# A change to a kernel

A Trainium2 kernel in raw Bass. Each change is traced through the code before it is run; then its result is given, and at the end why.

## The inputs

From the reference program:

~~~python
kernel_name = 'mk_conv_preact_d2_conv_nhwc512_r4_a4fb91'
~~~

The reference program's inputs, by name, type and shape:

~~~text
x: float32 [8, 56, 56, 128]
L0_conv_W_u: float32 [256, 128]
L0_conv_b_u: float32 [256]
L0_conv_W_v: float32 [256, 128]
L0_conv_b_v: float32 [256]
L0_conv_W_o: float32 [128, 256]
L0_conv_b_o: float32 [128]
L0_conv_rpe_in_w: float32 [128, 2]
L0_conv_rpe_in_b: float32 [128]
L0_conv_rpe_h_w: float32 [3, 128, 128]
L0_conv_rpe_h_b: float32 [3, 128]
L0_conv_rpe_out_w: float32 [256, 128]
L0_conv_rpe_out_b: float32 [256]
L1_conv_Wq: float32 [128, 128]
L1_conv_Wk: float32 [128, 128]
L1_conv_Wv: float32 [128, 128]
L1_conv_conv_w: float32 [128, 128, 1, 1]
L1_conv_proj_w: float32 [128, 128]
L1_conv_proj_b: float32 [128]
~~~

## The kernel

This version passes the check below. Parts that the changes do not touch are left out, as marked.

~~~python
from contextlib import ExitStack
import concourse.bass as bass
from concourse import mybir
BATCH, SIDE, CH = 8, 56, 128
TOK = SIDE * SIDE
EXP = 2 * CH
GROUP_CH = 4
TAPS = 2 * SIDE - 1
NFFT = 2 * SIDE
NF = NFFT // 2 + 1
HEADS, HD = 8, 16
TT = 112
TPC = 4
COLS = TT * TPC
NCH = TOK // COLS
RC = 4 * TAPS
NRC = TAPS * NFFT // RC
CC = 8
NCC = EXP // CC
PADW = 64
HK = 96
QKM = 2 * HD + 1
# ... lines 23 to 27 left out
def bcast(ap, axis, n):
    shape = list(ap.shape)
    shape.insert(axis, n)
    return ap.unsqueeze(axis).to_broadcast(shape)
def strided(ap, at, dims):
    return bass.AP(ap.tensor, ap.offset + at, [list(ap.ap[0])] + [list(d) for d in dims])
class Net:
    pass
def scratch(nc, t):
    def dram(name, shape):
        return nc.dram_tensor(name, shape, F32, kind="Internal").ap()
    t.XR = dram("x_rms", (BATCH, CH, TOK))
    t.V = dram("conv_in", (BATCH, SIDE, EXP, PADW))
    t.S = dram("shortcut", (BATCH, CH, TOK))
    t.G = dram("taps", (EXP, TAPS, NFFT))
    t.Y = dram("conv_out", (BATCH, EXP, TOK))
    t.X1 = dram("x_mid", (BATCH, CH, TOK))
    t.XN = dram("x_mid_normed", (BATCH, CH, TOK))
# ... lines 46 to 48 left out
WU, WV, WO, RH, RO, WQ, WK, WVV, PW = 0, 2, 4, 6, 9, 11, 12, 13, 14
def load_weights(nc, t, k):
    with ExitStack() as ctx:
        raw = ctx.enter_context(nc.sbuf_tensor("w_raw", [128, WEIGHT_TILES, 128], F32))
        ps = [ctx.enter_context(nc.psum_tensor(f"w_ps{n}", [128, 512], F32)) for n in range(4)]
# ... lines 54 to 59 left out
        rows = [
# ... lines 61 to 63 left out
            (RH, 3, t.L0_conv_rpe_h_w.rearrange("a p c -> p a c")),
            (RO, 2, t.L0_conv_rpe_out_w.rearrange("(a p) c -> p a c", p=128)),
# ... lines 66 to 68 left out
        biases = [
# ... lines 70 to 72 left out
            (5, 3, t.L0_conv_rpe_h_b.rearrange("a p -> p a")),
            (8, 2, t.L0_conv_rpe_out_b.rearrange("(a p) -> p a", p=128)),
        ]
        consts_in = [(k.ident[:], t.c_ident), (k.avg[:], t.c_avg), (k.fwd_h[:], t.c_fwd_h),
                     (k.fwd_w[:], t.c_fwd_w), (k.tap_p[:], t.c_tap_p), (k.tap_q[:], t.c_tap_q),
                     (k.inv_w[:], t.c_inv_w), (k.inv_h[:], t.c_inv_h), (k.same4[:], t.c_same4), (k.same8[:], t.c_same8),
                     (k.rpe_in[0:2, :], t.L0_conv_rpe_in_w.rearrange("o i -> i o")),
                     (k.rpe_in[2:3, :], t.L0_conv_rpe_in_b.rearrange("(a o) -> a o", a=1)),
                     (k.proj_b[:], t.L1_conv_proj_b.rearrange("(a o) -> a o", a=1).to_broadcast([128, CH]))]
        @block.sync
        def _(sp):
            for at, n, src in rows:
                dst = raw[:, at:at + n, :] if n > 1 else raw[:, at, :]
                sp.dma_start(dst, src).then_inc(loaded, 16)
        @block.scalar
        def _(act):
            for at, n, src in biases:
                act.dma_start(k.bias[:, at:at + n], src, allow_slow_non_contiguous=True).then_inc(consts, 16)
            for dst, src in consts_in:
                act.dma_start(dst, src, allow_slow_non_contiguous=True).then_inc(consts, 16)
            act.wait_ge(consts, 16 * (len(biases) + len(consts_in)))
            act.wait_ge(loaded, 16 * len(rows))
        @block.vector
        def _(dve):
            dve.memset(k.ones[:], 1.0).then_inc(filled, 1)
# ... lines 98 to 104 left out
            dve.tensor_scalar(k.w[:, WVV, :].rearrange("p (d h) -> p d h", h=HEADS), ps[3][:, 128:256].rearrange("p (h d) -> p d h", h=HEADS),
                              2.0, None, ALU.mult).then_inc(copied, 1)
# ... lines 107 to 109 left out
        def _(pe):
            pe.wait_ge(loaded, 16 * len(rows))
            pe.wait_ge(consts, 16 * (len(biases) + len(consts_in)))
            for n in range(4):
                lo, hi = 4 * n, min(4 * n + 4, WEIGHT_TILES)
                for m in range(lo, hi):
                    last = pe.transpose(ps[n][:, 128 * (m - lo):128 * (m - lo) + 128], raw[:, m, :], k.ident[:])
                last.then_inc(turned, 1)
class GroupStats:
    def __init__(self, ctx, nc, name):
        def sb(n, shape):
            return ctx.enter_context(nc.sbuf_tensor(f"{name}_{n}", shape, F32))
        def sem(n):
            return ctx.enter_context(nc.semaphore(f"{name}_{n}"))
# ... lines 124 to 130 left out
        self.scale = sb("scale", [128, 1])
        self.shift = sb("shift", [128, 1])
        self.ps = ctx.enter_context(nc.psum_tensor(f"{name}_ps", [128, 512], F32))
# ... lines 134 to 137 left out
    def on_vector(self, dve, b):
        dve.wait_ge(self.s_parts, (b + 1) * NCH)
        dve.sem_inc(self.s_seen, 1)
# ... lines 141 to 146 left out
        dve.tensor_tensor(self.dev2[:], self.dev[:], self.dev[:], ALU.mult).then_inc(self.s_dev2, 1)
        dve.wait_ge(self.s_dev_ps, b + 1)
        dve.tensor_tensor(self.var[:], self.ps[:, 2:3], self.gm[:, 1:2], ALU.add).then_inc(self.s_var, 1)
        dve.wait_ge(self.s_var, b + 1)
        dve.tensor_scalar(self.var[:], self.var[:], 1e-5, None, ALU.add).then_inc(self.s_var_eps, 1)
        dve.wait_ge(self.s_std, b + 1)
        dve.reciprocal(self.scale[:], self.std[:]).then_inc(self.s_scale, 1)
        dve.wait_ge(self.s_scale, b + 1)
        dve.tensor_scalar(self.shift[:], self.gm[:, 0:1], self.scale[:, 0:1], -1.0, ALU.mult, ALU.mult).then_inc(self.s_shift, 1)
# ... lines 156 to 161 left out
    def on_scalar(self, act, b):
        act.wait_ge(self.s_var_eps, b + 1)
        act.activation(self.std[:], self.var[:], ACT.Sqrt).then_inc(self.s_std, 1)
def project_in(nc, t, k):
    with ExitStack() as ctx:
        def sb(n, shape):
            return ctx.enter_context(nc.sbuf_tensor(n, shape, F32))
        def psum(n):
            return ctx.enter_context(nc.psum_tensor(n, [128, 512], F32))
        def sem(n):
            return ctx.enter_context(nc.semaphore(n))
        x_in = [sb(f"x_in{n}", [TT, NCH * TPC, CH]) for n in range(2)]
        xT, xg, xr, short = ([sb(f"{n}{m}", [128, TOK]) for m in range(2)] for n in ("xT", "xg", "xr", "short"))
        sq = [sb(f"x_sq{n}", [128, COLS]) for n in range(2)]
        rt, rt_eps, rinv = sb("rt", [TT, NCH * TPC]), sb("rt_eps", [TT, NCH * TPC]), sb("rinv", [TT, NCH * TPC])
# ... lines 177 to 179 left out
        ps_ss = psum("ps_sumsq")
        ps_t, ps_bc, ps_v = ([psum(f"{n}{m}") for m in range(2)] for n in ("ps_turn", "ps_bcast", "ps_v"))
# ... lines 182 to 188 left out
        def cols(c):
            return slice(c * COLS, (c + 1) * COLS)
        def images(eng, body):
# ... lines 192 to 195 left out
            with eng.Fori(0, BATCH // 2 - 1) as i:
# ... lines 197 to 201 left out
        def _(sp):
            with sp.Fori(0, BATCH // 2) as i:
                for a in range(2):
                    b = i * 2 + a
                    sp.wait_ge(x_turned, b * NCH + NCH)
                    src = t.x_rows[bass.ds(b * TOK, TOK), :]
                    sp.dma_start(x_in[a][:], src.rearrange("(a p) c -> p a c", p=TT)).then_inc(x_loaded[a], 16)
# ... lines 209 to 213 left out
        def _(pe):
            pe.sem_inc(x_turned, 2 * NCH)
            pe.sem_inc(ss_ready, 2)
            def body(b, a, turn, norm, project):
                if turn:
                    pe.wait_ge(x_loaded[a], (b + 2 - a) * 8 + 16)
                for c in range(NCH + 1):
                    if c < NCH and project:
                        pe.wait_ge(rinv_ready, b + 1)
                        for m in range(TPC):
                            last = pe.transpose(ps_bc[c % 2][:, m * TT:(m + 1) * TT], rinv[:, c * TPC + m:c * TPC + m + 1].to_broadcast([TT, 128]),
                                                k.ident[0:TT, 0:TT])
                        last.then_inc(bc_ready, 1)
                    if c < NCH and turn:
                        pe.wait_ge(x_copied, (b + 2) * NCH + c + 1)
                        for m in range(TPC):
                            last = pe.transpose(ps_t[(a * NCH + c) % 2][:, m * TT:(m + 1) * TT], x_in[a][:, c * TPC + m, :], k.ident[0:TT, 0:TT])
                        last.then_inc(x_turned, 1)
                    if c and norm:
                        pe.wait_ge(sq_ready, (b + 1) * NCH + c)
                        for m in range(TPC):
                            last = pe.matmul(ps_ss[0:TT, (c - 1) * TPC + m:(c - 1) * TPC + m + 1], sq[(c - 1) % 2][:, m * TT:(m + 1) * TT], k.ones[:, 0:1],
                                             start=True, stop=True)
                        last.then_inc(ss_ready, 1)
# ... lines 238 to 246 left out
        def _(act):
            act.sem_inc(x_copied, 2)
            act.sem_inc(v_ready, 2)
            for n in range(2):
                act.sem_inc(v_stored[n], 32)
                act.sem_inc(xr_stored[n], 16)
                act.sem_inc(short_stored[n], 16)
            act.wait_ge(v_cleared, 2)
            def body(b, a, turn, norm, project):
                def silu(c):
                    n = (a * NCH + c) % 2
                    act.wait_ge(v_stored[n], (b - a) * (NCH * 16) + ((a * NCH + c) // 2 + 1) * 32)
                    for h in range(2):
                        act.wait_ge(v_ps_ready, (b * NCH + c) * 2 + h + 1)
                        act.activation(v_sb[n][:, h, :, 0:SIDE], ps_v[h][:, 0:COLS].rearrange("p (r w) -> p r w", w=SIDE), ACT.Silu,
                                       bias=k.bias[:, 2 + h:3 + h]).then_inc(v_ready, 1)
                def store(c):
                    n = (a * NCH + c) % 2
                    act.wait_ge(v_ready, (b * NCH + c) * 2 + 4)
                    for h in range(2):
                        dst = t.V[bass.ds(b, 1), c * ROWS:(c + 1) * ROWS, h * 128:(h + 1) * 128, :]
                        act.dma_start(dst.rearrange("b r c w -> c (b r) w"), v_sb[n][:, h]).then_inc(v_stored[n], 16)
                if turn:
                    act.wait_ge(copies_read, b + 3)
                for c in range(NCH + 2):
                    if c > 1 and project:
                        silu(c - 2)
                    if c < NCH and turn:
                        act.wait_ge(x_turned, (b + 4) * NCH + c + 1)
                        act.activation(xT[a][:, cols(c)], ps_t[(a * NCH + c) % 2][:, 0:COLS], ACT.Copy).then_inc(x_copied, 1)
                    if c < NCH and norm:
                        act.wait_ge(xg_ready, (b + 1) * NCH + c + 1)
                        act.wait_ge(ss_ready, (b + 1) * NCH + c + 1)
                        act.activation(sq[c % 2][:], xg[1 - a][:, cols(c)], ACT.Square).then_inc(sq_ready, 1)
                    if c > 1 and project:
                        store(c - 2)
                if turn:
                    gs.on_scalar(act, b + 2)
                if norm:
                    act.wait_ge(ss_ready, (b + 2) * NCH + 2)
                    act.activation(rt[:], ps_ss[0:TT, 0:NCH * TPC], ACT.Sqrt, scale=1.0 / CH).then_inc(rt_ready, 1)
                    act.wait_ge(short_ready, (b + 2) * NCH)
                    act.dma_start(t.S[bass.ds(b + 1, 1)].rearrange("b p t -> (b p) t"), short[1 - a][:]).then_inc(short_stored[1 - a], 16)
                if project:
                    act.wait_ge(xr_ready, b * NCH + NCH + 1)
                    act.dma_start(t.XR[bass.ds(b, 1)].rearrange("b p t -> (b p) t"), xr[a][:]).then_inc(xr_stored[a], 16)
            images(act, body)
            for n in range(2):
                act.wait_ge(xr_stored[n], 16 * (BATCH // 2 + 1))
                act.wait_ge(short_stored[n], 16 * (BATCH // 2 + 1))
                act.wait_ge(v_stored[n], 32 * (BATCH * NCH // 2 + 1))
        @block.vector
        def _(dve):
            dve.sem_inc(copies_read, 2)
            dve.sem_inc(xr_ready, 1)
            def body(b, a, turn, norm, project):
                if norm:
                    dve.wait_ge(short_stored[1 - a], (b - a) * 8 + 16 + 16 * a)
                    if project:
                        dve.wait_ge(xr_ready, b * NCH + 1)
                if project:
                    dve.wait_ge(xr_stored[a], (b - a) * 8 + 16)
                for c in range(NCH + 1):
                    if c and project:
                        dve.wait_ge(bc_ready, b * NCH + c)
                        dve.tensor_tensor(xr[a][:, cols(c - 1)], xg[a][:, cols(c - 1)], ps_bc[(c - 1) % 2][:, 0:COLS], ALU.mult).then_inc(xr_ready, 1)
                    if c < NCH and norm:
                        dve.tensor_scalar(xg[1 - a][:, cols(c)], xT[1 - a][:, cols(c)], gs.scale[:, 0:1], gs.shift[:, 0:1], ALU.mult, ALU.add)\
                           .then_inc(xg_ready, 1)
                    if c and turn:
                        dve.wait_ge(x_copied, (b + 2) * NCH + c + 2)
                        dve.bn_stats(gs.parts[:, c - 1, :], xT[a][:, cols(c - 1)]).then_inc(gs.s_parts, 1)
                    if c < NCH and norm:
                        dve.wait_ge(xg_ready, (b + 1) * NCH + c + 1)
                        dve.scalar_tensor_tensor(out=short[1 - a][:, cols(c)], in0=xT[1 - a][:, cols(c)], scalar=k.bias[:, 4:5],
                                                 in1=xg[1 - a][:, cols(c)], op0=ALU.add, op1=ALU.add).then_inc(short_ready, 1)
                if norm:
                    dve.wait_ge(short_ready, (b + 2) * NCH)
                    dve.sem_inc(copies_read, 1)
                if turn:
                    gs.on_vector(dve, b + 2)
                if norm:
                    dve.wait_ge(rt_ready, b + 2)
                    dve.tensor_scalar(rt_eps[:], rt[:], 1e-8, None, ALU.add).then_inc(eps_ready, 1)
                    dve.wait_ge(eps_ready, b + 2)
                    dve.reciprocal(rinv[:], rt_eps[:]).then_inc(rinv_ready, 1)
                    dve.wait_ge(rinv_ready, b + 2)
            images(dve, body)
def make_taps(nc, t, k):
    with ExitStack() as ctx:
        def sb(n, shape):
            return ctx.enter_context(nc.sbuf_tensor(n, shape, F32))
        def psum(n):
            return ctx.enter_context(nc.psum_tensor(n, [128, 512], F32))
        def sem(n):
            return ctx.enter_context(nc.semaphore(n))
# ... lines 343 to 480 stand in the diff
        def sb(n, shape):
            return ctx.enter_context(nc.sbuf_tensor(n, shape, F32))
        def psum(n):
            return ctx.enter_context(nc.psum_tensor(n, [128, 512], F32))
        def sem(n):
            return ctx.enter_context(nc.semaphore(n))
        g_in = sb("g_in", [TAPS, CC, TAPS])
        g_half = sb("g_half", [TAPS, 2, CC, NF])
        spec = [sb(f"spec{n}", [NFFT, 2, PC]) for n in range(2)]
        v_in = [sb(f"v_in{n}", [HK, CC * PADW]) for n in range(2)]
        x_half = [sb(f"x_half{n}", [120, CC // 2, 2, NF]) for n in range(2)]
        terms = sb("terms", [NFFT, 4, PC])
        prod = [sb(f"prod{n}", [NFFT, 2, PC]) for n in range(2)]
        q_half = sb("q_half", [2 * NF, CC // 2, 2, SIDE])
        y_sb = [sb(f"y_sb{n}", [2 * SIDE, CC // 2, SIDE]) for n in range(2)]
        ps_g, ps_x, ps_q, ps_y = psum("ps_g"), psum("ps_x"), psum("ps_q"), psum("ps_y")
        ps_z = [[psum(f"ps_z{m}{n}") for n in range(2)] for m in range(2)]
        cleared = sem("bufs_cleared")
        g_loaded, g_ps, g_read, spec_read = sem("g_loaded"), sem("g_ps"), sem("g_read"), sem("spec_read")
        v_loaded = [sem(f"v_loaded{n}") for n in range(2)]
        x_ps, x_half_r, z_ps, terms_r, prod_r, q_ps, q_r = (sem(n) for n in ("x_ps", "x_half_r", "z_ps", "terms_r", "prod_r", "q_ps", "q_r"))
        y_ps, y_r = sem("y_ps"), sem("y_r")
        y_stored = [sem(f"y_stored{n}") for n in range(2)]
        block = ctx.enter_context(nc.Block())
        def chunks(eng, body):
            with eng.Fori(0, NCC // 2 - 1) as i:
                for a in range(2):
                    body(i * 2 + a, a)
            for a in range(2):
                body(NCC - 2 + a, a)
        def inside(c, b=0):
            return not isinstance(c, int) or c * BATCH + b < NCC * BATCH
        @block.sync
        def _(sp):
            def load_taps(c):
                sp.dma_start(g_in[:], t.G[bass.ds(c * CC, CC), :, 0:TAPS].rearrange("c p q -> p c q")).then_inc(g_loaded, 16)
            load_taps(0)
            sp.wait_ge(cleared, 2)
            def body(c, a):
                for b in range(BATCH):
                    sp.wait_ge(x_ps, c * BATCH + b + 1)
                    sp.dma_start(v_in[b % 2][0:SIDE, :], t.V[b, :, bass.ds(c * CC, CC), :].rearrange("h c w -> h (c w)")).then_inc(v_loaded[b % 2], 16)
                    if b == 2 and inside(c + 1):
                        sp.wait_ge(g_ps, c * 4 + 2)
                        load_taps(c + 1)
            chunks(sp, body)
        @block.gpsimd
        def _(pool):
            for n in range(2):
# ... lines 530 to 533 left out
        def _(pe):
            pe.sem_inc(x_ps, 2)
            def taps(c, part):
                if not isinstance(c, int) or c or part:
# ... lines 538 to 540 left out
                if part < 2:
                    for x in range(4):
                        last = pe.matmul(ps_g[0:TAPS, x * 2 * NF:(x + 1) * 2 * NF], g_in[:, 4 * part + x, :], k.tap_p[:], start=True, stop=True)
                else:
                    for ri in range(2):
                        last = pe.matmul(ps_g[0:NFFT, 0:PC], k.tap_q[:, 2 * (part - 2) + ri, :],
                                         g_half[:, ri].rearrange("p c f -> p (c f)"), start=(ri == 0), stop=(ri == 1))
                last.then_inc(g_ps, 1)
            def image_h(n, b):
                pe.wait_ge(v_loaded[b % 2], (n - b) * 8 + (b // 2 + 1) * 16)
                pe.wait_ge(x_half_r, n + 1)
                for c in range(CC // 2):
                    last = pe.matmul(ps_x[0:120, c * 2 * NF:(c + 1) * 2 * NF], v_in[b % 2][:, c * 2 * PADW:c * 2 * PADW + 120], k.fwd_h[:],
                                     start=True, stop=True)
                last.then_inc(x_ps, 1)
            def image_w(n, b):
                pe.wait_ge(x_half_r, n + 2)
                pe.wait_ge(terms_r, n + 1)
                for x in range(2):
                    last = pe.matmul(ps_z[b % 2][x][0:NFFT, 0:PC], k.fwd_w[:, x, :], x_half[b % 2][:].rearrange("p c a f -> p (c a f)"), start=True, stop=True)
                last.then_inc(z_ps, 1)
            def back_w(n, b):
                pe.wait_ge(prod_r, n * 2 + 4)
                for c in range(CC // 2):
                    for x in range(2):
                        last = pe.matmul(ps_q[0:2 * NF, c * NFFT:(c + 1) * NFFT], prod[b % 2][:, x, c * 2 * NF:(c + 1) * 2 * NF],
                                         k.inv_w[:, x, :], start=(x == 0), stop=(x == 1))
                last.then_inc(q_ps, 1)
            def back_h(n):
                pe.wait_ge(q_r, n + 1)
                pe.wait_ge(y_r, n + 1)
                for x in range(2):
                    last = pe.matmul(ps_y[0:2 * SIDE, 0:CC // 2 * SIDE], k.inv_h[:, x, :], q_half[:, :, x, :],
                                     start=(x == 0), stop=(x == 1))
                last.then_inc(y_ps, 1)
            for part in range(4):
                taps(0, part)
# ... lines 578 to 582 left out
            def body(c, a):
                for b in range(BATCH):
# ... lines 585 to 591 left out
                    if b < 4 and inside(c + 1):
                        taps(c + 1, b)
            chunks(pe, body)
        @block.scalar
        def _(act):
            act.sem_inc(x_half_r, 1)
            for n in range(2):
                act.sem_inc(y_stored[n], 32)
            def copy_x(n, b):
                act.wait_ge(x_ps, n + 3)
                for a, lo in ((0, 0), (1, 64)):
                    for x, to in ((0, 0), (1, 64)):
                        src = ps_x[lo:lo + SIDE, 0:PC].rearrange("p (c x f) -> p c x f", x=2, f=NF)[:, :, x]
                        last = act.activation(x_half[b % 2][to:to + SIDE, :, a], src, ACT.Copy)
                last.then_inc(x_half_r, 1)
            def copy_taps(c, a, part):
                act.wait_ge(g_ps, c * 4 + part + 1)
                if part < 2:
                    act.activation(g_half[:, :, 4 * part:4 * part + 4, :].rearrange("p r c f -> p c r f"),
                                   ps_g[0:TAPS, 0:PC].rearrange("p (c r f) -> p c r f", r=2, f=NF), ACT.Copy).then_inc(g_read, 1)
# ... lines 612 to 614 left out
            def store(c, b):
                act.wait_ge(y_r, c * BATCH + b + 2)
                dst = t.Y[b, bass.ds(c * CC, CC), :].rearrange("(c a) (h w) -> a h c w", a=2, w=SIDE)
                for x in range(2):
                    act.dma_start(dst[x], y_sb[b % 2][x * SIDE:(x + 1) * SIDE]).then_inc(y_stored[b % 2], 16)
# ... lines 620 to 624 left out
            def body(c, a):
                for b in range(BATCH):
# ... lines 627 to 633 left out
                    if b:
                        store(c, b - 1)
                store(c, BATCH - 1)
# ... lines 637 to 640 left out
        def _(dve):
            dve.sem_inc(y_r, 1)
            dve.sem_inc(terms_r, 2)
            dve.sem_inc(spec_read, 2)
            dve.sem_inc(prod_r, 2)
            def multiply(n, b, a):
                dve.wait_ge(z_ps, n + 1)
                dve.wait_ge(prod_r, n * 2 + 2)
                for x, s, z in ((0, 0, 0), (1, 1, 1), (2, 0, 1), (3, 1, 0)):
                    last = dve.tensor_tensor(terms[:, x, :], spec[a][:, s, :], ps_z[b % 2][z][0:NFFT, 0:PC], ALU.mult)
                last.then_inc(terms_r, 1)
                dve.wait_ge(terms_r, n + 3)
                dve.tensor_tensor(prod[b % 2][:, 0, :], terms[:, 0, :], terms[:, 1, :], ALU.subtract).then_inc(prod_r, 1)
                dve.tensor_tensor(prod[b % 2][:, 1, :], terms[:, 2, :], terms[:, 3, :], ALU.add).then_inc(prod_r, 1)
# ... lines 655 to 660 left out
            def body(c, a):
                for b in range(BATCH):
# ... lines 663 to 665 left out
                    elif inside(c + 1):
                        dve.sem_inc(spec_read, 1)
# ... lines 668 to 671 left out
def project_out(nc, t, k):
    with ExitStack() as ctx:
        def sb(n, shape):
            return ctx.enter_context(nc.sbuf_tensor(n, shape, F32))
        def psum(n):
            return ctx.enter_context(nc.psum_tensor(n, [128, 512], F32))
        def sem(n):
            return ctx.enter_context(nc.semaphore(n))
# ... lines 680 to 688 left out
        ps_u = [psum(f"ps_u{n}") for n in range(4)]
        ps = [psum(f"ps_wo{n}") for n in range(2)]
# ... lines 691 to 696 left out
        def images(eng, body):
            with eng.Fori(0, BATCH // 2 - 1) as i:
# ... lines 699 to 702 left out
        def cols(c):
            return slice(c * COLS, (c + 1) * COLS)
        def inside(n):
            return not isinstance(n, int) or n < N
        @block.sync
        def _(sp):
            def load(b, a):
                for x, (lo, hi) in enumerate(PARTS):
                    at, part = slice(lo * COLS, hi * COLS), loaded[a * len(PARTS) + x]
                    sp.wait_ge(x1_ready, b * NCH + hi)
                    for dst, src in ((xr[a][:, at], t.XR[bass.ds(b, 1), :, at]), (s[a][:, at], t.S[bass.ds(b, 1), :, at])):
                        sp.dma_start(dst, src.rearrange("b p t -> (b p) t")).then_inc(part, 16)
                    sp.dma_start(y[a][:, :, at], t.Y[bass.ds(b, 1)].rearrange("b (a p) t -> p (b a) t", p=128)[:, :, at]).then_inc(part, 16)
            def store(b, a):
                sp.wait_ge(x1_ready, b * NCH + 3 * NCH)
                sp.dma_start(t.X1[bass.ds(b, 1)].rearrange("b p t -> (b p) t"), x1[a][:]).then_inc(x1_stored[a], 16)
                sp.wait_ge(xn_ready, b * 4 + 12)
                sp.dma_start(t.XN[bass.ds(b, 1)].rearrange("b p t -> (b p) t"), xn[:]).then_inc(xn_stored, 16)
            for a in range(2):
                load(a, a)
            with sp.Fori(1, BATCH // 2) as i:
                for a in range(2):
                    load(i * 2 + a, a)
                    store(i * 2 + a - 2, a)
            for a in range(2):
                store(BATCH - 2 + a, a)
        @block.tensor
        def _(pe):
# ... lines 731 to 738 left out
            def body(b, a):
                for c in range(NCH):
# ... lines 741 to 743 left out
                    for h in range(2):
                        last = pe.matmul(ps[m][:, 0:COLS], k.w[:, WO + h, :], z[m][:, h, :], start=(h == 0), stop=(h == 1))
                    last.then_inc(o_ps, 1)
# ... lines 747 to 753 left out
        def _(dve):
            dve.sem_inc(x1_ready, 2 * NCH)
            dve.sem_inc(z_ready, 2)
            def gated(b, at):
                n = b * NCH + at
                dve.wait_ge(u_ready, n * 2 + 6)
                dve.tensor_tensor(z[at % 2][:], u[at % 2][:], y[at // NCH % 2][:, :, cols(at % NCH)], ALU.mult).then_inc(z_ready, 1)
            def body(b, a):
                dve.wait_ge(x1_stored[a], (b - a) * 8 + 16)
                dve.wait_ge(xn_ready, b * 4 + 4)
                for c in range(NCH):
# ... lines 765 to 768 left out
                    dve.tensor_tensor(x1[a][:, cols(c)], s[a][:, cols(c)], ps[m][:, 0:COLS], ALU.add).then_inc(x1_ready, 1)
# ... lines 770 to 776 left out
        def _(pool):
            def body(b, a):
                pool.wait_ge(gs.s_shift, b + 1)
                pool.wait_ge(xn_stored, (b + 1) * 16)
                pool.sem_inc(norm_seen, 1)
                for m in range(4):
                    at = slice(m * TOK // 4, (m + 1) * TOK // 4)
                    pool.tensor_scalar(xn[:, at], x1[a][:, at], gs.scale[:, 0:1], gs.shift[:, 0:1], ALU.mult, ALU.add).then_inc(xn_ready, 1)
            images(pool, body)
        @block.scalar
        def _(act):
            act.sem_inc(u_ready, 4)
            act.sem_inc(xn_ready, 8)
            act.sem_inc(xn_stored, 16)
            for m in range(2):
                act.sem_inc(x1_stored[m], 16)
            def silu(b, at):
                n, m = b * NCH + at, at % 2
                for h in range(2):
                    act.wait_ge(u_ps, n * 2 + h + 1)
                    act.wait_ge(z_ready, n + 1)
                    act.activation(u[m][:, h, :], ps_u[2 * m + h][:, 0:COLS], ACT.Silu, bias=k.bias[:, h:h + 1]).then_inc(u_ready, 1)
# ... lines 799 to 809 left out
def attend(nc, t, k):
    TB, BPB, GB, GU = 112, 4, 28, 14
    NB = BATCH * TOK // (TB * BPB)
    NU = 2 * NB
    UPI = NU // BATCH
    AHEAD = 3
    NIN = 3
    RPI = TOK // 16
    RH = RPI // 2
    with ExitStack() as ctx:
        def sb(n, shape):
            return ctx.enter_context(nc.sbuf_tensor(n, shape, F32))
        def psum(n, shape=(128, 512)):
            return ctx.enter_context(nc.psum_tensor(n, list(shape), F32))
        def sem(n):
            return ctx.enter_context(nc.semaphore(n))
        xn = [sb(f"xn_in{m}", [128, BPB * TB]) for m in range(3)]
        qkv = [sb(f"qkv{m}", [TB, BPB, 3 * CH]) for m in range(2)]
        sq = [sb(f"sq{m}", [TB, 2, 3 * CH]) for m in range(2)]
        nsq, nsc, nrm, rn = ([sb(f"{n}{m}", [TB, BPB, 24]) for m in range(2)] for n in ("nsq", "nsq_c", "nrm", "rnorm"))
        st_v = [sb(f"st_v{m}", [TB, BPB, CH]) for m in range(2)]
# ... lines 831 to 844 left out
        res = [sb(f"res{m}", [RH, 4, CH]) for m in range(4)]
        ps_a, ps_m, ps_o, ps_f = (psum(n) for n in ("ps_qkv", "ps_mix", "ps_o", "ps_fin"))
        ps_s, ps_l = psum("ps_s", (128, 2, 512)), psum("ps_l", (128, 2, 512))
# ... lines 848 to 863 left out
        ROUNDS = (BATCH) * UPI + 3 + 8
# ... lines 865 to 867 left out
        def _(sp):
            def load_xn(n):
                if n >= 3:
                    sp.wait_ge(qkv_ps, (n - 2) * BPB)
                b, c = n // NCH, n % NCH
                sp.dma_start(xn[n % 3][:], t.XN[b, :, c * BPB * TB:(c + 1) * BPB * TB]).then_inc(xn_loaded[n % 3], 16)
            def turn(n):
                sp.wait_ge(st_r, n + 1)
                at = slice(n * BPB * TB, (n + 1) * BPB * TB)
                sp.dma_start(t.VT[at].rearrange("(j p) x -> p j x", p=TB), st_v[n % 2][:]).then_inc(st_stored[n % 2], 16)
                sp.dma_start(t.QK[at].rearrange("(j p) h x -> p j (h x)", p=TB), st_qk[n % 2][:].rearrange("p j h x -> p j (h x)")).then_inc(st_stored[n % 2], 16)
                m = n % NIN
                if n < NIN:
                    sp.wait_ge(cleared, m + 1)
                else:
                    sp.wait_ge(o_r, 2 * (n - NIN) + 2)
                sp.wait_ge(st_stored[n % 2], 32 * (n // 2 + 1))
                v = t.VT[at].rearrange("(g r a q) (d h) -> a q d g r h", q=4, r=2, a=2, h=HEADS)
                for a in range(2):
                    for q in range(4):
                        at8 = (4 * a + q) * HEADS
                        sp.dma_start(vb[m][64 * a + q:64 * a + 64:4, :, :, at8:at8 + HEADS], v[a, q]).then_inc(in_loaded[m], 16)
                sp.dma_start(qk[m][:], t.QK[at].rearrange("(g n) h x -> (n h) g x", n=16)).then_inc(in_loaded[m], 16)
            for n in range(3):
                load_xn(n)
            for n in range(NB):
                if n + 3 < NB:
                    load_xn(n + 3)
                if n % NCH == 3:
                    b = n // NCH
                    if b > 1:
                        sp.wait_ge(f_ps, 8 * (b - 1))
                    sp.dma_start(x1[b % 2][:], t.X1[b]).then_inc(x1_loaded[b % 2], 16)
                turn(n)
        @block.gpsimd
        def _(pool):
            for m in range(NIN):
                pool.memset(vb[m][:], 0.0).then_inc(cleared, 1)
            for i in range(NU):
# ... lines 907 to 909 left out
                pool.tensor_tensor(kb[i % 2][:], bcast(km[i % 2][:], 3, 4), bcast(bcast(k.same4[:], 1, HD), 1, GU), ALU.mult).then_inc(k_r, 1)
        @block.tensor
        def _(pe):
            def project(bk):
# ... lines 914 to 918 left out
                pe.matmul(ps_a[0:TB, 0:3 * CH], xn[n % 3][:, j * TB:(j + 1) * TB], k.w[:, WQ:WQ + 3, :].rearrange("p a c -> p (a c)"),
# ... lines 920 to 922 left out
            def scores(i):
# ... lines 924 to 929 left out
                for g, gb in groups(i):
                    for a in range(2):
                        to = ps_s[64 * a:64 * a + 64, g // 7, g % 7 * 64:g % 7 * 64 + 64]
                        last = pe.matmul(to, v[:, gb, a, :], v[:, gb, a, :], start=True, stop=True)
                last.then_inc(s_ps, 1)
            def mix(i):
# ... lines 936 to 940 left out
                for g, gb in groups(i):
                    for a in range(2):
                        rows = slice(64 * a, 64 * a + 64)
                        last = pe.matmul(ps_m[rows, g * QKM:(g + 1) * QKM], eb[i % 2][rows, g, :], qk[n % NIN][rows, gb, 0:QKM], start=True, stop=True)
                last.then_inc(m_ps, 1)
            def logits(i):
# ... lines 947 to 950 left out
                for g in range(GU):
                    for s in range(4):
                        rows, half = slice(32 * s, 32 * s + 32), 64 * (s % 2)
                        last = pe.matmul(ps_l[half:half + 64, s // 2, g * HD:(g + 1) * HD], kb[i % 2][rows, g].rearrange("p d m -> p (d m)"), qm[i % 2][rows, g, :],
                                         start=True, stop=True)
                last.then_inc(l_ps, 1)
            def outputs(i):
# ... lines 958 to 961 left out
                for g, gb in groups(i):
                    for a in range(2):
                        last = pe.matmul(ps_o[64 * a:64 * a + 64, g * HD:(g + 1) * HD], vb[n % NIN][:, gb, a, :], pn[i % 2][:, a, g, :], start=True, stop=True)
                last.then_inc(o_ps, 1)
            def final(b, u):
                lo, e0 = u // 4 * RH, u % 4 * 4
# ... lines 968 to 972 left out
                for e in range(4):
                    to = ps_f[0:RH, e * CH:(e + 1) * CH]
                    pe.matmul(to, oT[b % 2][:, e0 + e, lo:lo + RH], k.w[:, PW, :], start=True, stop=False)
                    at = (e0 + e) * RPI + lo
                    last = pe.matmul(to, x1[b % 2][:, at:at + RH], k.ident[:], start=False, stop=True)
# ... lines 978 to 998 left out
        def _(act):
# ... lines 1000 to 1010 left out
            def root(n):
                act.wait_ge(nsc_r, n + 1)
                act.activation(nrm[n % 2][:], nsc[n % 2][:], ACT.Sqrt).then_inc(nrm_r, 1)
# ... lines 1014 to 1031 left out
            def store(b, u):
                act.wait_ge(f_r, b * 8 + u + 1)
                lo, e0 = u // 4 * RH, u % 4 * 4
                rows = t.out_rows[b * TOK:(b + 1) * TOK].rearrange("(e r) c -> r e c", e=HD)
                act.dma_start(rows[lo:lo + RH, e0:e0 + 4, :], res[u % 4][:]).then_inc(out_stored[u % 4], 16)
# ... lines 1037 to 1060 left out
        def _(dve):
            def squares(pr):
                n, a = pr // 2, pr % 2
                dve.wait_ge(qkv_read, pr * 2 + 2)
                dve.tensor_reduce(nsq[n % 2][:, 2 * a:2 * a + 2, :], sq[pr % 2][:].rearrange("p j (h d) -> p j h d", d=HD), AX, ALU.add).then_inc(nsq_r, 1)
# ... lines 1066 to 1068 left out
            def normalize(n):
                a = n % 2
                dve.wait_ge(nrm_r, n + 1)
                dve.reciprocal(rn[a][:], nrm[a][:]).then_inc(rn_r, 1)
                if n >= 2:
                    dve.wait_ge(st_stored[a], 32 * (n // 2))
                dve.tensor_copy(st_qk[a][:, :, :, QKM], nrm[a][:, :, 16:24])
                dve.wait_ge(rn_r, n + 1)
                for x, at in ((0, 0), (1, HD + 1)):
                    dve.tensor_tensor(st_qk[a][:, :, :, at:at + HD], qkv[a][:, :, x * CH:(x + 1) * CH].rearrange("p j (h d) -> p j h d", d=HD),
                                      bcast(rn[a][:, :, 8 * x:8 * x + 8], 3, HD), ALU.mult)
                dve.tensor_tensor(st_v[a][:].rearrange("p j (d h) -> p j d h", h=HEADS), qkv[a][:, :, 2 * CH:].rearrange("p j (d h) -> p j d h", h=HEADS),
                                  bcast(rn[a][:, :, 16:24], 2, HD), ALU.mult).then_inc(st_r, 1)
# ... lines 1082 to 1151 left out
        def sb(n, shape):
            return ctx.enter_context(nc.sbuf_tensor(n, shape, F32))
        k.w = sb("weights", [128, WEIGHT_TILES, 128])
        k.bias = sb("biases", [128, 10])
        k.ident, k.avg, k.ones = sb("ident", [128, 128]), sb("group_avg", [128, 128]), sb("ones", [128, 128])
        k.rpe_in = sb("rpe_in", [3, 128])
# ... lines 1158 to 1168 left out
def tables():
# ... lines 1170 to 1172 left out
    taps = np.arange(TAPS) - (SIDE - 1)
# ... lines 1174 to 1187 left out
    cq, sq = np.cos(a), np.sin(a)
# ... lines 1189 to 1206 left out
def kernel(**inputs):
# ... lines 1208 to 1216 left out
    t.__dict__.update({n[3:]: nc.dram_tensor(n, a.shape, _mybir.dt.from_np(a.dtype), kind="ExternalInput").ap()
# ... lines 1218 to 1224 left out
~~~

## The check

Each version is built for the chip and then run in the instruction-level simulator with its race detector on. The run must end, and the outputs must be finite and agree with the reference within bounds. A version can fail by a data race, a semaphore race, a deadlock, NaN or inf, wrong values, a read of memory that it has not written, or a refusal by the build. The simulator fills memory that was never written with NaN and refuses most reads of bytes that still belong to an earlier tile.

## Change 1, to the kernel above

~~~diff
--- before.py
+++ after.py
@@ -343,138 +343,170 @@
         W = 4
         STEPS = NRC // W
         ROUNDS = 4
+        LAST = (ROUNDS - 1) * STEPS
         acts = sb("acts", [128, NRC * RC])
-        coords = [sb(f"coords{n}", [3, W * RC]) for n in range(2)]
-        pos, sq = ([sb(f"{n}{m}", s) for m in range(count)] for n, s, count in
-                         (("pos_relu", [128, RC], 2 * W), ("pos_sq", [128, RC], W)))
-        rt, rt_eps, rinv = sb("pos_rt", [TAPS, 4 * W]), sb("pos_eps", [TAPS, 4 * W]), sb("pos_rinv", [TAPS, 4 * W])
+        coords = sb("coords", [128, STEPS, RC])
+        rpe4 = sb("rpe_in4", [128, 128])
+        hb = sb("rpe_h_b4", [128, ROUNDS - 1, 128])
+        norm = sb("pos_norm", [128, STEPS, RC])
+        sq = [sb(f"pos_sq{m}", [128, RC]) for m in range(2 * W)]
+        rt, rinv = ([sb(f"{n}{m}", [128, RC]) for m in range(2)] for n in ("pos_rt", "pos_rinv"))
         taps = [sb(f"taps_sb{n}", [128, 2, RC]) for n in range(4)]
-        ps_t = [psum(f"ps_pos{n}") for n in range(W)]
-        ps_bc = [psum(f"ps_pos_bc{n}") for n in range(3)]
+        ps_t = [psum(f"ps_pos{n}") for n in range(5)]
         ps_ss = psum("ps_pos_ss")
-        c_loaded = [sem(f"coords_loaded{n}") for n in range(2)]
+        ps_bc = [psum(f"ps_pos_bc{n}") for n in range(2)]
+        c_loaded = sem("coords_loaded")
         lin, relu, sqr, ss, rt_s = sem("pos_lin"), sem("pos_relu_r"), sem("pos_sq_r"), sem("pos_ss"), sem("pos_rt_r")
-        eps, inv, bc, act_r = sem("pos_eps_r"), sem("pos_inv"), sem("pos_bc"), sem("acts_ready")
-        g_ps, g_sb = sem("taps_ps"), sem("taps_copied")
+        n_r, inv, bc, act_r = sem("pos_norm_r"), sem("pos_inv"), sem("pos_bc"), sem("acts_ready")
+        g_ps, g_lo, g_hi = sem("taps_ps"), sem("taps_lo_copied"), sem("taps_hi_copied")
         g_stored = [sem(f"taps_stored{n}") for n in range(4)]
         block = ctx.enter_context(nc.Block())
+        flat = t.G.rearrange("(a p) r q -> p a (r q)", p=128)
         def at_cols(n):
-            return bass.ds(n * RC, RC)
+            return slice(n * RC, (n + 1) * RC)
         @block.sync
         def _(sp):
-            for s in range(STEPS):
-                if s >= 2:
-                    sp.wait_ge(lin, (s - 1) * W)
-                sp.dma_start(coords[s % 2][:], t.c_coords[:, s * W * RC:(s + 1) * W * RC]).then_inc(c_loaded[s % 2], 16)
+            for m in range(W):
+                at = 32 * m
+                src = t.c_coords.rearrange("i (s m c) -> i s m c", m=W, c=RC)[:, :, m, :]
+                sp.dma_start(coords[at:at + 3], src).then_inc(c_loaded, 16)
+                sp.dma_start(rpe4[at:at + 3, :], k.rpe_in[:]).then_inc(c_loaded, 16)
+                sp.dma_start(hb[at:at + 1], t.L0_conv_rpe_h_b.rearrange("(o a) p -> o a p", o=1)).then_inc(c_loaded, 16)
+            for at in range(NRC):
+                sp.wait_ge(g_lo, at + 1)
+                sp.wait_ge(g_hi, at + 1)
+                sp.dma_start(flat[:, :, at_cols(at)], taps[at % 4][:]).then_inc(g_stored[at % 4], 16)
+            for n in range(4):
+                sp.wait_ge(g_stored[n], 16 * (NRC // 4))
+        def rectified(j):
+            return (j ^ 1) + 1
         @block.tensor
         def _(pe):
-            def linear(r, s):
+            def linear(i, m):
+                r, s, j = i // STEPS, i % STEPS, i * W + m
+                if j >= 5:
+                    pe.wait_ge(sqr, j - 4)
+                    pe.wait_ge(relu, rectified(j - 5))
+                if r == 0:
+                    rows = slice(32 * m, 32 * m + 3)
+                    pe.matmul(ps_t[j % 5][:, 0:RC], rpe4[rows, :], coords[rows, s, :], start=True, stop=True).then_inc(lin, 1)
+                else:
+                    if m == 0 and s == 0:
+                        pe.wait_ge(relu, i * W)
+                    pe.matmul(ps_t[j % 5][:, 0:RC], k.w[:, RH + r - 1, :], acts[:, at_cols(s * W + m)], start=True, stop=False)
+            def bias(i):
+                r, s = i // STEPS, i % STEPS
+                pe.wait_ge(n_r, i - STEPS + 1)
                 for m in range(W):
-                    at = (s + r * STEPS) * W + m
-                    if r or not isinstance(s, int) or s:
-                        pe.wait_ge(relu, at - W + 1)
-                    if r == 0:
-                        pe.wait_ge(c_loaded[s % 2], (s // 2 + 1) * 16)
-                        lhs, rhs = k.rpe_in[:], coords[s % 2][:, m * RC:(m + 1) * RC]
+                    row = slice(32 * m, 32 * m + 1)
+                    pe.matmul(ps_t[(i * W + m) % 5][:, 0:RC], hb[row, r - 1, :], norm[row, s, :], start=False, stop=True).then_inc(lin, 1)
+            def sums(i):
+                pe.wait_ge(sqr, i * W + W)
+                if i:
+                    pe.wait_ge(rt_s, i)
+                for m in range(W):
+                    last = pe.matmul(ps_ss[32 * m:32 * m + 32, 0:RC], k.ones[:, 0:32], sq[i % 2 * W + m][:], start=True, stop=True)
+                last.then_inc(ss, 1)
+            def spread(i, pair):
+                pe.wait_ge(inv, i - LAST + 1)
+                for m in (2 * pair, 2 * pair + 1):
+                    at = (i - LAST) * W + m
+                    if at >= 2:
+                        pe.wait_ge(act_r, at - 1)
+                    row = slice(32 * m, 32 * m + 1)
+                    pe.matmul(ps_bc[at % 2][:, 0:RC], k.ones[row, :], rinv[i % 2][row, :], start=True, stop=True).then_inc(bc, 1)
+            pe.wait_ge(c_loaded, 16 * 3 * W)
+            for i in range(ROUNDS * STEPS + 3):
+                steps = i < ROUNDS * STEPS
+                if steps:
+                    linear(i, 0)
+                if 0 <= i - 2 < ROUNDS * STEPS:
+                    sums(i - 2)
+                if i - 3 >= LAST:
+                    spread(i - 3, 0)
+                if steps:
+                    linear(i, 1)
+                if i - 3 >= LAST:
+                    spread(i - 3, 1)
+                if steps:
+                    linear(i, 2)
+                    linear(i, 3)
+                    if i >= STEPS:
+                        bias(i)
+            for at in range(NRC):
+                pe.wait_ge(act_r, at + 1)
+                for h in range(2):
+                    if at >= 2:
+                        pe.wait_ge(g_hi if h else g_lo, at - 1)
                     else:
-                        pe.wait_ge(act_r, at - NRC + 1 + 2 * W)
-                        lhs, rhs = k.w[:, RH + r - 1, :], acts[:, at_cols(s * W + m)]
-                    pe.matmul(ps_t[m][:, 0:RC], lhs, rhs, start=True, stop=True).then_inc(lin, 1)
-            def sums_and_spread(at, spread_last, first):
-                for m in range(W):
-                    pe.wait_ge(sqr, at * W + m + 1)
-                    for x in range(4):
-                        last = pe.matmul(ps_ss[0:TAPS, 4 * m + x:4 * m + x + 1], sq[m][:, x * TAPS:(x + 1) * TAPS], k.ones[:, 0:1],
-                                         start=True, stop=True)
-                    if m == W - 1:
-                        last.then_inc(ss, 1)
-                    if spread_last:
-                        spread(at - 1, m, first)
-            def spread(at, m, first):
-                pe.wait_ge(inv, at + 1)
-                if m == 3:
-                    pe.wait_ge(act_r, at * W + 1 + 2 * W)
-                elif not first:
-                    pe.wait_ge(act_r, at * W + 2 * W)
-                for x in range(4):
-                    last = pe.transpose(ps_bc[m % 3][:, x * TAPS:(x + 1) * TAPS], rinv[:, 4 * m + x:4 * m + x + 1].to_broadcast([TAPS, 128]),
-                                        k.ident[0:TAPS, 0:TAPS])
-                last.then_inc(bc, 1)
-            linear(0, 0)
-            for r in range(ROUNDS):
-                def step(s, nxt):
-                    known = r == 0 and isinstance(s, int)
-                    sums_and_spread(s + r * STEPS, not (known and s == 0), known and s == 1)
-                    if nxt is not None:
-                        linear(*nxt)
-                if r == 0:
-                    for s in range(STEPS - 1):
-                        step(s, (r, s + 1))
-                else:
-                    with pe.Fori(0, STEPS - 1) as s:
-                        step(s, (r, s + 1))
-                step(STEPS - 1, (r + 1, 0) if r + 1 < ROUNDS else None)
-            for m in range(W):
-                spread(ROUNDS * STEPS - 1, m, False)
-            with pe.Fori(0, NRC // 2) as i:
-                for n in range(2):
-                    at = i * 2 + n
-                    pe.wait_ge(act_r, at + (ROUNDS - 1) * NRC + 1 + 2 * W)
-                    for h in range(2):
-                        pe.wait_ge(g_sb, at * 2 + h + 1)
-                        pe.matmul(ps_t[2 * n + h][:, 0:RC], k.w[:, RO + h, :], acts[:, at_cols(at)], start=True, stop=True).then_inc(g_ps, 1)
+                        pe.wait_ge(relu, ROUNDS * NRC)
+                    pe.matmul(ps_t[2 * (at % 2) + h][:, 0:RC], k.w[:, RO + h, :], acts[:, at_cols(at)], start=True, stop=True).then_inc(g_ps, 1)
         @block.scalar
         def _(act):
-            for n in range(4):
-                act.sem_inc(g_stored[n], 16)
-            for r in range(ROUNDS):
-                bias = 0.0 if r == 0 else k.bias[:, 4 + r:5 + r]
-                def step(s, half):
-                    for m in range(W):
-                        at = (s + r * STEPS) * W + m
-                        act.wait_ge(lin, at + 1)
-                        act.activation(sq[m][:], ps_t[m][:, 0:RC], ACT.Square, bias=bias).then_inc(sqr, 1)
-                        act.wait_ge(act_r, at + 1)
-                        act.activation(pos[half * W + m][:], ps_t[m][:, 0:RC], ACT.Relu, bias=bias).then_inc(relu, 1)
-                    act.wait_ge(ss, s + r * STEPS + 1)
-                    act.activation(rt[:], ps_ss[0:TAPS, 0:4 * W], ACT.Sqrt, scale=1.0 / CH).then_inc(rt_s, 1)
-                with act.Fori(0, STEPS // 2) as i:
-                    for a in range(2):
-                        step(i * 2 + a, (r * STEPS + a) % 2)
-                step(STEPS - 1, (r * STEPS + STEPS - 1) % 2)
-            act.wait_ge(act_r, ROUNDS * NRC + 2 * W)
-            act.sem_inc(g_sb, 4)
-            flat = t.G.rearrange("(a p) r q -> p a (r q)", p=128)
-            def store(at, n):
-                act.wait_ge(g_sb, at * 2 + 6)
-                act.dma_start(flat[:, :, at_cols(at)], taps[n][:]).then_inc(g_stored[n], 16)
-            with act.Fori(0, NRC // 4) as i:
-                for n in range(4):
-                    at = i * 4 + n
-                    act.wait_ge(g_stored[n], i * 16 + 16)
-                    for h in range(2):
-                        act.wait_ge(g_ps, at * 2 + h + 1)
-                        act.activation(taps[n][:, h, :], ps_t[2 * (n % 2) + h][:, 0:RC], ACT.Identity,
-                                       bias=k.bias[:, 8 + h:9 + h]).then_inc(g_sb, 1)
-                    store(at, n)
-            for n in range(4):
-                act.wait_ge(g_stored[n], 16 * (NRC // 4 + 1))
+            def squares(i):
+                if i >= 2:
+                    act.wait_ge(ss, i - 1)
+                for m in range(W):
+                    j = i * W + m
+                    act.wait_ge(lin, j + 1)
+                    if m % 2:
+                        act.wait_ge(relu, rectified(j))
+                    act.activation(sq[i % 2 * W + m][:], ps_t[j % 5][:, 0:RC], ACT.Square).then_inc(sqr, 1)
+            def root(i):
+                act.wait_ge(ss, i + 1)
+                if i >= 2:
+                    act.wait_ge(n_r, i - 1)
+                act.activation(rt[i % 2][:], ps_ss[:, 0:RC], ACT.Sqrt, scale=1.0 / CH).then_inc(rt_s, 1)
+            for i in range(ROUNDS * STEPS + 2):
+                if i >= 2:
+                    root(i - 2)
+                if i < ROUNDS * STEPS:
+                    squares(i)
+            for at in range(NRC):
+                if at >= 4:
+                    act.wait_ge(g_stored[at % 4], 16 * (at // 4))
+                act.wait_ge(g_ps, at * 2 + 1)
+                act.activation(taps[at % 4][:, 0, :], ps_t[2 * (at % 2)][:, 0:RC], ACT.Identity, bias=k.bias[:, 8:9]).then_inc(g_lo, 1)
         @block.vector
         def _(dve):
-            dve.sem_inc(act_r, 2 * W)
-            with dve.Fori(0, ROUNDS * STEPS // 2) as i:
-                for half in range(2):
-                    at = i * 2 + half
-                    dve.wait_ge(rt_s, at + 1)
-                    dve.tensor_scalar(rt_eps[:], rt[:], 1e-8, None, ALU.add).then_inc(eps, 1)
-                    dve.wait_ge(eps, at + 1)
-                    dve.reciprocal(rinv[:], rt_eps[:]).then_inc(inv, 1)
-                    dve.wait_ge(inv, at + 1)
-                    for m in range(W):
-                        dve.wait_ge(bc, at * W + m + 1)
-                        dve.wait_ge(relu, at * W + m + 1)
-                        dve.tensor_tensor(acts[:, at_cols(at % STEPS * W + m)], pos[half * W + m][:], ps_bc[m % 3][:, 0:RC], ALU.mult)\
-                           .then_inc(act_r, 1)
+            def rectify(i):
+                for m in (1, 0, 3, 2):
+                    j = i * W + m
+                    dve.wait_ge(lin, j + 1)
+                    if m % 2 == 0:
+                        dve.wait_ge(sqr, j + 1)
+                    dve.tensor_scalar(acts[:, at_cols(i % STEPS * W + m)], ps_t[j % 5][:, 0:RC], 0.0, None, ALU.max).then_inc(relu, 1)
+            def update(i):
+                s = i % STEPS
+                dve.wait_ge(rt_s, i + 1)
+                if i < STEPS:
+                    dve.tensor_scalar(norm[:, s, :], rt[i % 2][:], 1e-8, None, ALU.add).then_inc(n_r, 1)
+                else:
+                    dve.wait_ge(n_r, i - STEPS + 1)
+                    dve.scalar_tensor_tensor(out=norm[:, s, :], in0=norm[:, s, :], scalar=1e-8, in1=rt[i % 2][:], op0=ALU.mult, op1=ALU.add).then_inc(n_r, 1)
+                if i >= LAST:
+                    dve.wait_ge(n_r, i + 1)
+                    if i >= LAST + 2:
+                        dve.wait_ge(bc, (i - LAST - 1) * W)
+                    dve.reciprocal(rinv[i % 2][:], norm[:, s, :]).then_inc(inv, 1)
+            def normalize(i):
+                for m in range(W):
+                    at = (i - LAST) * W + m
+                    dve.wait_ge(bc, at + 1)
+                    dve.wait_ge(relu, i * W + W)
+                    dve.tensor_tensor(acts[:, at_cols(at)], acts[:, at_cols(at)], ps_bc[at % 2][:, 0:RC], ALU.mult).then_inc(act_r, 1)
+            for i in range(ROUNDS * STEPS + 3):
+                if 0 <= i - 2 < ROUNDS * STEPS:
+                    update(i - 2)
+                if i - 3 >= LAST:
+                    normalize(i - 3)
+                if i < ROUNDS * STEPS:
+                    rectify(i)
+            for at in range(NRC):
+                if at >= 4:
+                    dve.wait_ge(g_stored[at % 4], 16 * (at // 4))
+                dve.wait_ge(g_ps, at * 2 + 2)
+                dve.tensor_scalar(taps[at % 4][:, 1, :], ps_t[2 * (at % 2) + 1][:, 0:RC], k.bias[:, 9:10], None, ALU.add).then_inc(g_hi, 1)
 def convolve(nc, t, k):
     PC = CC * NF
     with ExitStack() as ctx:
~~~

### Trace

1. Inventory of the single hunk, in `make_taps`.
 - Constants: `LAST` is added.
 - SBUF: `coords` becomes [128, STEPS, RC]. `rpe4`, `hb` and `norm` are new. `sq` has 8 slots, `rt` and `rinv` two each, and `pos` and `rt_eps` go.
 - PSUM: `ps_t` has 5 banks, `ps_ss` 1, `ps_bc` 2.
 - Semaphores: one `c_loaded`; `n_r` replaces `eps`; `g_lo` and `g_hi` replace `g_sb`.
 - SP: loads four copies at partitions 0, 32, 64, 96, and now stores the taps.
 - PE: `linear`, `bias`, `sums`, `spread`, and an output loop.
 - ACT: `squares`, `root`, low half of the taps.
 - DVE: `rectify`, `update`, `normalize`, high half.

2. Sizes. RC = 444, NRC = 28, STEPS = 7, LAST = 21, so 28 steps of 4 tiles make 112 tiles. PSUM needs 5+1+2 = 8 banks, which is the limit exactly. SBUF per partition: acts 49728, coords 12432, rpe4 512, hb 1536, norm 12432, sq 14208, rt and rinv 7104, taps 14208. That is 112160 bytes, far below 208 KiB even with the weights.

3. Loads. `c_coords` viewed as `i (s m c)` and indexed at m gives [3,7,444], matching `coords[at:at+3]`. Column (s*4+m)*444 agrees with the old slice. `rpe4[at:at+3]` takes the [3,128] `k.rpe_in`, filled in `load_weights`, whose ACT block waits for `consts`. `hb[at:at+1]` takes [1,3,128]. There are twelve DMAs, 192 counts, and PE waits `16 * 3 * W` = 192. Only the full total is used, so sharing one semaphore is safe.

4. Is the deferred normalization the same function? Before, x_r = relu(W x + b)/(rms + eps), with rms taken before relu. Now u_r = relu(W u + b·N), where N is the running product, because `bias(i)` adds `hb` times `norm`. The rms of the new value is N·rms_old, and N_new = N·(rms_old+eps) = rt + 1e-8·N. That is the `scalar_tensor_tensor` form exactly. Since N is positive, relu commutes with it. Round 0 takes its bias from row 2 of `rpe_in`. Dividing by N in the last round restores x_4.

5. Do the rows line up? `sums` writes `ps_ss[32m:32m+32]` from a 32-column slice of ones, so all 128 partitions are written and `root` reads no unwritten row. `norm[32m]` is tile m's value, read by `bias` at row 32m; `rinv[32m]` is read likewise by `spread`. lhsT [1,128] and rhs [1,444] share the partition. The Trainium skill's tensor engine page places tiles at 0/32/64/96, so the starts are permitted.

6. Could row tiles collide in a bank? The PSUM page warns of TensorE writes from different row tiles to one bank and quadrant. In round 0, successive `linear` calls use banks j%5, all distinct, with reuse only after semaphore waits. `spread` puts m=0 and m=2 in bank 0, but `if at >= 2: pe.wait_ge(act_r, at - 1)` waits until DVE has read the earlier one. `bias` m adds into the bank of a full 128-row matmul. Its row group overlaps the full array, and matmuls complete in program order. The four sums are column tiles in disjoint quadrants, which the page permits.

7. Accumulation bits: for step 7, tiles 28..31 use banks 3,4,0,1. No other start=True touches these before `bias(7)` closes them; sums and spread use other banks. `lin` is raised only by `bias` in later rounds, once per tile in order, so `lin >= j+1` still means tile j complete.

8. Rectify order is 1,0,3,2. `rectified(0)` = 2, (1) = 1, (2) = 4, (3) = 3: these match the counts. Even tile: ACT reads, then DVE on `sqr, j+1`. Odd tile: DVE reads, then ACT on `relu`. No two engines read one bank together. Could the pair lock? DVE 1 needs only lin; ACT 0 needs only lin; DVE 0 then ACT 1 follow. It cannot.

9. Bank reuse at `linear(i,m)`: j=5 waits sqr 1 and relu 2, so tile 0 is read by both. j=8 waits sqr 4 and relu `rectified(3)` = 3. Both readers are covered.

10. `acts`: `linear(7,0)` waits relu 28; later ones wait for far more than tile j-28. `rectify(i)` overwrites columns PE has just read, but only after lin from `bias(i,m)`, later in PE order. `normalize` waits `relu, i*W+W` before reading in place.

11. Slots. `squares(i)` waits ss i-1, so sums(i-2) has finished with its half of `sq`. `sums(i)` waits rt_s i, so root(i-1) has left `ps_ss`. `root(i)` waits n_r i-1, meaning update(i-2) has read rt[i%2]. `bias(i)` waits n_r i-6, i.e. update(i-7). update(i) rewrites that norm only after rt_s i+1, behind sums, squares and bias(i). `rinv`: i=23 waits bc 4, all of spread(21).

12. Deadlock across the skew, at iteration 24. PE linear(24,0) needs relu for tile 91 (step 22), already available. sums(22) needs squares(22) and root(21), which ACT issues in iteration 23. spread(21,0) needs inv 1 from DVE iteration 23. linear(24,1) needs tile 92, rectify(23), also DVE iteration 23. spread(21,1) needs act_r 1: DVE iteration 24 does update(22), needing root(22), needing sums(22), already issued; then normalize m=0, whose bc exists. bias(24) needs n_r 18. At the round start i=21, relu 84 requires rectify(20), with squares(20) needing ss 19 = sums(18), issued in PE iteration 20. No cycle appears.

13. Is the last square, tile 111 in bank 1, ordered before the output matmul there? `relu >= 112` alone implies only sqr 111. PE, however, has passed sums(27), which waits sqr 112, so it is ordered. The output loop uses banks 0..3; at=2 waits g_lo 1 and g_hi 1. ACT and DVE read different banks.

14. Taps: at=4 waits g_stored[0] >= 16; SP stores after both g_lo and g_hi; final wait 16*7 = 112 equals seven stores. Bias columns 8 and 9 match the halves.

15. Engine rules: DVE ops have at most one PSUM tensor input; SBUF pairs both start at partition 0. Same-engine reads carry waits (`n_r, i+1` before the reciprocal). Unnormalized values over four rounds remain ordinary in fp32, and rt is positive before the reciprocal.

16. Weighing: no fault was found. The riskiest new access is the K=1 `bias` matmul accumulating onto the open group, with `norm` closed by `pe.wait_ge(n_r, i - STEPS + 1)`. What remains is a builder rule on mixed tile shapes that the printed lines do not show. The forecast is a pass.

Verdict before the run: it passes the check (chance of passing: 85 in 100).

### Result

The version passed the check. It also gave the right result on a Trainium2 chip.

## Why change 1 passed

A near version failed with a data race:

~~~text
PsumBankConflict: PSUM bank conflict (core 0): Activation READ(ps_pos0) and the earlier DVE READ(ps_pos0) both use PSUM bank 0, partitions 0-31, and nothing orders them: the earlier instruction is DVE instruction #312 and engine Activation is only synchronized with DVE instructions through #311.
Prior Instruction I-3449 : DVE TensorScalarPtr wait:S[pos_lin]>=1 out=[dt.float32@acts_set:[[12432, 128], [1, 444]]] in=[dt.float32@ps_pos0_set:[[512, 128], [1, 444]], 0] op0=AluOpType.max reverse0=False op1=AluOpType.bypass reverse1=False apply_transpose=False is_tensor_scalar_addr=False is_scalar_tensor_tensor=False is_tensor_tensor_scan=False negate_second_output=False  update:S[pos_relu_r]++1
[cut]
~~~

From that version to this one (the hunks that bear on the fault; 4 others are left out):

~~~diff
--- before.py
+++ after.py
@@ -379,24 +379,26 @@
             for n in range(4):
                 sp.wait_ge(g_stored[n], 16 * (NRC // 4))
+        def rectified(j):
+            return (j ^ 1) + 1
         @block.tensor
         def _(pe):
-            def linear(i):
+            def linear(i, m):
+                r, s, j = i // STEPS, i % STEPS, i * W + m
+                if j >= 5:
+                    pe.wait_ge(sqr, j - 4)
+                    pe.wait_ge(relu, rectified(j - 5))
+                if r == 0:
+                    rows = slice(32 * m, 32 * m + 3)
+                    pe.matmul(ps_t[j % 5][:, 0:RC], rpe4[rows, :], coords[rows, s, :], start=True, stop=True).then_inc(lin, 1)
+                else:
+                    if m == 0 and s == 0:
+                        pe.wait_ge(relu, i * W)
+                    pe.matmul(ps_t[j % 5][:, 0:RC], k.w[:, RH + r - 1, :], acts[:, at_cols(s * W + m)], start=True, stop=False)
+            def bias(i):
                 r, s = i // STEPS, i % STEPS
-                if i == 0:
-                    pe.wait_ge(c_loaded, 16 * 3 * W)
+                pe.wait_ge(n_r, i - STEPS + 1)
                 for m in range(W):
-                    if i:
-                        pe.wait_ge(sqr, (i - 1) * W + m + 1)
-                        pe.wait_ge(relu, (i - 1) * W + m + 1)
-                    if r == 0:
-                        rows = slice(32 * m, 32 * m + 3)
-                        pe.matmul(ps_t[m][:, 0:RC], rpe4[rows, :], coords[rows, s, :], start=True, stop=True).then_inc(lin, 1)
-                    else:
-                        pe.matmul(ps_t[m][:, 0:RC], k.w[:, RH + r - 1, :], acts[:, at_cols(s * W + m)], start=True, stop=False)
-                if r:
-                    pe.wait_ge(n_r, i - STEPS + 1)
-                    for m in range(W):
-                        row = slice(32 * m, 32 * m + 1)
-                        pe.matmul(ps_t[m][:, 0:RC], hb[row, r - 1, :], norm[row, s, :], start=False, stop=True).then_inc(lin, 1)
+                    row = slice(32 * m, 32 * m + 1)
+                    pe.matmul(ps_t[(i * W + m) % 5][:, 0:RC], hb[row, r - 1, :], norm[row, s, :], start=False, stop=True).then_inc(lin, 1)
             def sums(i):
                 pe.wait_ge(sqr, i * W + W)
@@ -434,9 +445,12 @@
         def _(act):
             def squares(i):
+                if i >= 2:
+                    act.wait_ge(ss, i - 1)
                 for m in range(W):
-                    act.wait_ge(lin, i * W + m + 1)
-                    if i and m == 0:
-                        act.wait_ge(ss, i)
-                    act.activation(sq[m][:], ps_t[m][:, 0:RC], ACT.Square).then_inc(sqr, 1)
+                    j = i * W + m
+                    act.wait_ge(lin, j + 1)
+                    if m % 2:
+                        act.wait_ge(relu, rectified(j))
+                    act.activation(sq[i % 2 * W + m][:], ps_t[j % 5][:, 0:RC], ACT.Square).then_inc(sqr, 1)
             def root(i):
                 act.wait_ge(ss, i + 1)
@@ -455,7 +471,10 @@
         def _(dve):
             def rectify(i):
-                for m in range(W):
-                    dve.wait_ge(lin, i * W + m + 1)
-                    dve.tensor_scalar(acts[:, at_cols(i % STEPS * W + m)], ps_t[m][:, 0:RC], 0.0, None, ALU.max).then_inc(relu, 1)
+                for m in (1, 0, 3, 2):
+                    j = i * W + m
+                    dve.wait_ge(lin, j + 1)
+                    if m % 2 == 0:
+                        dve.wait_ge(sqr, j + 1)
+                    dve.tensor_scalar(acts[:, at_cols(i % STEPS * W + m)], ps_t[j % 5][:, 0:RC], 0.0, None, ALU.max).then_inc(relu, 1)
             def update(i):
                 s = i % STEPS
~~~

`squares` on ScalarE and `rectify` on VectorE both read every `ps_t` bank, and `lin` by itself does not order the two reads. The PSUM page's rule decides the case: two engines on one bank and quadrant collide, read against read included.

This version orders each pair of readers. Even tiles go to ScalarE first, because `rectify` has `if m % 2 == 0: dve.wait_ge(sqr, j + 1)`. Odd tiles go to VectorE first, because `squares` has `if m % 2: act.wait_ge(relu, rectified(j))`. VectorE takes tiles in order 1, 0, 3, 2, so tile j is increment `(j ^ 1) + 1`: 2, 1, 4, 3 for the first four. Each engine can start on its own tile, so the alternation makes no cycle.

The near version had neither wait. Its `rectify` waited for `lin, i * W + m + 1` and its `squares` for the same count, plus `ss` at m == 0 from the second step on. The message names `ps_pos0`, bank 0, and VectorE instruction I-3449 with only `wait:S[pos_lin]>=1`; that is tile 0. The Activation side is likely the Square of tile 0. `linear` keeps the bank safe on reuse with `sqr, j - 4` and `relu, rectified(j - 5)`.

The trace in hindsight. Step 8 decided it: it paired the two readers of each bank and recounted the `relu` positions 2, 1, 4, 3. Steps 9 and 13 closed reuse, including tile 111 in bank 1, which `relu` at 112 does not cover but `sums(27)` does through `sqr` 112. Step 16 ranked the `bias` matmul as the riskiest access, while the near version's run points to the pair in step 8. The doubt about row-tile matmuls adding into an open full-array group is settled by the check and by the chip result. `load_weights` filling `k.rpe_in` rests on partly omitted lines.

To carry over. When a change lets ScalarE and VectorE both read the same PSUM bank after one matmul, look for a wait that orders the two reads. If one engine takes tiles out of order, recompute which semaphore count stands for which tile.
